# A change to a kernel

A Trainium2 kernel in Tile for eight cores. Each change is traced through the code before it is run; then its result is given, and at the end why.

## The inputs

From the reference program:

~~~python
kernel_name = 'mk_decoder_preln_d1_seqx_r8_529eca'
~~~

The reference program's inputs, by name, type and shape, before any split over the cores:

~~~text
x: bfloat16 [4, 256, 128]
ctx_1024: bfloat16 [4, 1601, 128]
L0_attn_w_attn: bfloat16 [384, 128]
L0_attn_b_attn: bfloat16 [384]
L0_attn_w_proj: bfloat16 [128, 128]
L0_attn_b_proj: bfloat16 [128]
L0_xattn_Wq: bfloat16 [128, 128]
L0_xattn_bq: bfloat16 [128]
L0_xattn_Wk: bfloat16 [128, 128]
L0_xattn_bk: bfloat16 [128]
L0_xattn_Wv: bfloat16 [128, 128]
L0_xattn_bv: bfloat16 [128]
L0_xattn_Wo: bfloat16 [128, 128]
L0_xattn_bo: bfloat16 [128]
L0_ffn_router_w: bfloat16 [128, 8]
L0_ffn_router_b: bfloat16 [8]
L0_ffn_routed_w1: bfloat16 [8, 128, 64]
L0_ffn_routed_w3: bfloat16 [8, 128, 64]
L0_ffn_routed_w2: bfloat16 [8, 64, 128]
L0_ffn_shared_w1: bfloat16 [2, 128, 64]
L0_ffn_shared_w3: bfloat16 [2, 128, 64]
L0_ffn_shared_w2: bfloat16 [2, 64, 128]
~~~

## The kernel

This version passes the check below. Lines that stand in the diff are not repeated here, as marked.

~~~python
import numpy as np
import ml_dtypes
import concourse.bass as bass
from concourse import mybir
BF = mybir.dt.bfloat16
F32 = mybir.dt.float32
ALU = mybir.AluOpType
ACTF = mybir.ActivationFunctionType
AX = mybir.AxisListType
D = 128
H = 16
HD = 8
# ... lines 13 to 19 stand in the diff
KEEP = 50
ISQ = 1.0 / float(np.sqrt(8.0))
GROUPS = [(24, 0, 0, 1), (40, 24, 0, 1), (64, 0, 1, 2)]
def input_shard_spec():
    return {
        "x": (("core_a", "core_b"), None, None),
        "ctx_1024": (("core_a", "core_b"), None, None),
    }
def _const_tables():
    a = np.zeros((8, 128, 384), np.float32)
    b = np.zeros((8, 128, 256 + 128 + 128 + 256 + 128 + 256), np.float32)
    t = np.arange(128)[:, None]
    j = np.arange(128)[None, :]
    for pid in range(8):
        par = pid % 2
        r = np.arange(64)
        tok = 2 * r + par
        strict = ((j < t) & (j > 0)).astype(np.float32)
        sel = (t == tok[None, :]).astype(np.float32)
        lneg = -(t < tok[None, :]).astype(np.float32)
        a[pid] = np.concatenate([np.eye(128), strict, sel, lneg], 1)
        first = np.ones((128, 128)) * (j > 0)
        smask1 = np.concatenate([first, (j < t).astype(np.float32)], 1)
        cz = (j > tok[:, None])
        def rows(m):
            o = np.zeros((128, m.shape[1]), np.float32)
            o[: m.shape[0]] = m
            return o
        pen0 = rows(cz[:24] * MASKED)
        pen1 = rows(cz[24:] * FAR)
        penb = rows(np.concatenate([np.zeros((64, 128)), cz * FAR], 1))
        eye = (j == tok[:, None])
        ney1 = rows((1 - eye[24:]) * MASKED)
        neyb = rows(np.concatenate([np.ones((64, 128)), 1 - eye], 1) * MASKED)
        b[pid] = np.concatenate([smask1, pen0, pen1, penb, ney1, neyb], 1)
    return a.astype(ml_dtypes.bfloat16), b.astype(ml_dtypes.bfloat16)
def kernel(tc, ins, outs):
    nc = tc.nc
    V, S, G, T, SP = nc.vector, nc.scalar, nc.gpsimd, nc.tensor, nc.sync
    out = outs[0]
    ta, tb = _const_tables()
    dca = nc.inline_tensor(ta, name="cst_a")
    dcb = nc.inline_tensor(tb, name="cst_b")
    from contextlib import ExitStack
# ... lines 64 to 80 stand in the diff
    S.dma_start(out=wa[:], in_=ins["L0_attn_w_attn"].rearrange("(c p) i -> p c i", p=128))
    pid = SP.partition_id()
    ca = cp.tile([128, 384], BF, name="ca")
# ... lines 84 to 89 stand in the diff
    S.dma_start(out=ctxr[:], in_=ins["ctx_1024"][0, 1536:1601, :])
# ... lines 91 to 131 stand in the diff
    w3 = cp.tile([128, 10, 64], BF, name="w3")
    w2 = cp.tile([128, 5, D], BF, name="w2")
    SP.dma_start(out=w1[:, 0:8, :], in_=ins["L0_ffn_routed_w1"].rearrange("e d h -> d e h"))
    SP.dma_start(out=w1[:, 8:10, :], in_=ins["L0_ffn_shared_w1"].rearrange("e d h -> d e h"))
    SP.dma_start(out=w3[:, 0:8, :], in_=ins["L0_ffn_routed_w3"].rearrange("e d h -> d e h"))
# ... lines 137 to 244 stand in the diff
        else:
            T.matmul(pf[:n, 0:128], lhsT=lneg[:, 0:n], rhs=s1[:, 0:128], start=True, stop=False)
# ... lines 247 to 304 stand in the diff
                    T.matmul(o, lhsT=s0[:], rhs=lr, start=False, stop=False)
                else:
# ... lines 307 to 429 stand in the diff
        cc.remote_dma_broadcast_einops(every[:], mine[:], remote_sem=recv, repeat="R p g f -> S p g R f")
        cc.wait_inc(recv, 16, acquire=[every[:]])
    ov = out[:, :, :].rearrange("b (r two) d -> r b (two d)", two=2)
    engs = [SP, S, SP]
    for gi, r0 in ((0, 0), (1, 24), (2, 64)):
        n = GROUPS[gi][0]
        engs[gi].dma_start(out=ov[r0:r0 + n], in_=every[:n, gi, :, :].rearrange("p (b two) d -> p b (two d)", two=2))
    es.close()
~~~

## The check

Each version is built for the chip and then run in the instruction-level simulator with its race detector on. The run must end, and the outputs must be finite and agree with the reference within bounds. A version can fail by a data race, a semaphore race, a deadlock, NaN or inf, wrong values, a read of memory that it has not written, or a refusal by the build. The simulator fills memory that was never written with NaN and refuses most reads of bytes that still belong to an earlier tile. Tile gives a tile its slot at its first write; tiles of one tag take their slots in the order in which the code first writes them, while other ready work may be reordered; a deadlock over slots is found when the kernel is built.

## Change 1, to the kernel above

~~~diff
--- before.py
+++ after.py
@@ -13,7 +13,7 @@
 NCTX = 1601
 NKT = 13
 EPS = 1e-5
-MASKED = -32768.0
+MASKED = -1.0e30
 FAR = -3.3e38
 TAKEN = -3.0e38
 PADV = -2.0e38
@@ -64,17 +64,32 @@
     es = ExitStack()
     cp = es.enter_context(tc.sbuf_pool(name="cp", bufs=1))
     wk = es.enter_context(tc.sbuf_pool(name="wk", bufs=2))
-    pp = es.enter_context(tc.sbuf_pool(name="pp", bufs=1))
     pb = es.enter_context(tc.sbuf_pool(name="pb", bufs=4))
     psc = es.enter_context(tc.psum_pool(name="psc", bufs=2))
     pso = es.enter_context(tc.psum_pool(name="pso", bufs=1))
-    psm = es.enter_context(tc.psum_pool(name="psm", bufs=3))
+    psx = es.enter_context(tc.psum_pool(name="psx", bufs=1))
+    pss = es.enter_context(tc.psum_pool(name="pss", bufs=2))
+    pools = {"c": (psc, 2), "o": (pso, 1), "x": (psx, 1), "s": (pss, 1)}
     def bc(ap, shape):
         return ap.to_broadcast(shape)
-    def misc(shape, dt=F32):
-        n = 512 if dt == F32 else 1024
-        t = psm.tile([128, n], dt, name="misc", tag="misc")
-        return t
+    def ps(tag, dt=F32):
+        pool, banks = pools[tag]
+        return pool.tile([128, banks * (512 if dt == F32 else 1024)], dt, name=f"ps_{tag}", tag=f"ps_{tag}")
+    hmask = cp.tile([128, H], F32, name="hmask")
+    G.memset(hmask[:], ISQ)
+    G.affine_select(out=hmask[:], in_=hmask[:], pattern=[[-HD, H]], compare_op=ALU.is_ge, fill=0.0, base=0, channel_multiplier=1)
+    G.affine_select(out=hmask[:], in_=hmask[:], pattern=[[HD, H]], compare_op=ALU.is_ge, fill=0.0, base=HD - 1, channel_multiplier=-1)
+    mhalf = cp.tile([128, 2], F32, name="mhalf")
+    G.memset(mhalf[:], -0.5)
+    brow = cp.tile([128, 7, D], BF, name="brow")
+    V.memset(brow[:], 0.0)
+    rrow = cp.tile([128, 8], BF, name="rrow")
+    V.memset(rrow[:], 0.0)
+    ones = cp.tile([128, 64], BF, name="ones")
+    V.memset(ones[:], 1.0)
+    negone = cp.tile([128, 64], BF, name="negone")
+    V.memset(negone[:], -1.0)
+    S.preload_act_table_set("exp_and_others")
     x_sb = cp.tile([128, 2, D], BF, name="x_sb")
     SP.dma_start(out=x_sb[:], in_=ins["x"][0].rearrange("(t p) d -> p t d", p=128))
     wa = cp.tile([128, 3, D], BF, name="wa")
@@ -84,6 +99,7 @@
     SP.dma_start(out=ca[:], in_=dca[bass.ds(pid, 1), :, :].rearrange("o p f -> (o p) f"))
     ident, smask0 = ca[:, 0:128], ca[:, 128:256]
     sel, lneg = ca[:, 256:320], ca[:, 320:384]
+    S.dma_start(out=brow[0:1, 0:3, :], in_=ins["L0_attn_b_attn"].rearrange("(o c d) -> o c d", o=1, c=3))
     ctxm = cp.tile([128, 12, D], BF, name="ctxm")
     SP.dma_start(out=ctxm[:], in_=ins["ctx_1024"][0, 0:1536, :].rearrange("(p k) d -> p k d", k=12))
     ctxr = cp.tile([65, D], BF, name="ctxr")
@@ -91,41 +107,37 @@
     wx = cp.tile([128, 5, D], BF, name="wx")
     SP.dma_start(out=wx[:, 0, :], in_=ins["L0_xattn_Wk"][:, :])
     SP.dma_start(out=wx[:, 1, :], in_=ins["L0_xattn_Wv"][:, :])
-    S.dma_start(out=wx[:, 2, :], in_=ins["L0_attn_w_proj"][:, :])
     cb = cp.tile([128, 1152], BF, name="cb")
     SP.dma_start(out=cb[:], in_=dcb[bass.ds(pid, 1), :, :].rearrange("o p f -> (o p) f"))
     smask1, pen0, pen1 = cb[:, 0:256], cb[:, 256:384], cb[:, 384:512]
     penb, ney1, neyb = cb[:, 512:768], cb[:, 768:896], cb[:, 896:1152]
+    SP.dma_start(out=wx[:, 2, :], in_=ins["L0_attn_w_proj"][:, :])
     SP.dma_start(out=wx[:, 3, :], in_=ins["L0_xattn_Wq"][:, :])
     SP.dma_start(out=wx[:, 4, :], in_=ins["L0_xattn_Wo"][:, :])
-    bcol = cp.tile([128, 6], BF, name="bcol")
-    ba = ins["L0_attn_b_attn"].rearrange("(c p) -> p c", p=128)
-    G.dma_start(out=bcol[:, 0:3], in_=ba)
-    for k, nm in enumerate(("L0_xattn_bq", "L0_xattn_bk", "L0_xattn_bv")):
-        G.dma_start(out=bcol[:, 3 + k:4 + k], in_=ins[nm].rearrange("(p o) -> p o", o=1))
-    brow = cp.tile([128, 2, D], BF, name="brow")
-    G.memset(brow[:], 0.0)
-    ones = cp.tile([128, 64], BF, name="ones")
-    G.memset(ones[:], 1.0)
-    negone = cp.tile([128, 64], BF, name="negone")
-    G.memset(negone[:], -1.0)
-    rrow = cp.tile([128, 8], BF, name="rrow")
-    G.memset(rrow[:], 0.0)
-    G.dma_start(out=brow[0:1, 0, :], in_=ins["L0_attn_b_proj"].rearrange("(o d) -> o d", o=1))
-    G.dma_start(out=brow[0:1, 1, :], in_=ins["L0_xattn_bo"].rearrange("(o d) -> o d", o=1))
+    for k, nm in ((3, "L0_xattn_bq"), (4, "L0_xattn_bk"), (5, "L0_xattn_bv"), (6, "L0_xattn_bo")):
+        G.dma_start(out=brow[0:1, k, :], in_=ins[nm].rearrange("(o d) -> o d", o=1))
+    prow = cp.tile([128, D], BF, name="prow")
+    G.memset(prow[:], 0.0)
+    G.dma_start(out=prow[0:1, :], in_=ins["L0_attn_b_proj"].rearrange("(o d) -> o d", o=1))
     G.dma_start(out=rrow[0:1, :], in_=ins["L0_ffn_router_b"].rearrange("(o d) -> o d", o=1))
-    hmask = cp.tile([128, H], F32, name="hmask")
-    G.memset(hmask[:], ISQ)
-    G.affine_select(out=hmask[:], in_=hmask[:], pattern=[[-HD, H]], compare_op=ALU.is_ge, fill=0.0, base=0, channel_multiplier=1)
-    G.affine_select(out=hmask[:], in_=hmask[:], pattern=[[HD, H]], compare_op=ALU.is_ge, fill=0.0, base=HD - 1, channel_multiplier=-1)
+    va = cp.tile([128, 2, 8, 17], BF, name="va")
+    G.memset(va[:, :, :, 16:17], 1.0)
+    vc = cp.tile([128, NKT, 8, 17], BF, name="vc")
+    G.memset(vc[:, :, :, 16:17], 1.0)
+    work, mk = {}, {}
+    for gi in (1, 2):
+        w = GROUPS[gi][3] * 128
+        work[gi] = cp.tile([128, w + 8], F32, name=f"work{gi}")
+        G.memset(work[gi][:, w:w + 8], PADV)
+        mk[gi] = cp.tile([128, w], BF, name=f"mk{gi}")
+        G.memset(mk[gi][:], 0.0)
+    mk[0] = pen0
     hm = {}
     for r in (4, 2):
         t = cp.tile([128, H // r, r], F32, name=f"hmx{r}")
         G.tensor_copy(t[:], hmask[:].rearrange("p (a r) -> p a r", r=r))
         o = cp.tile([128, r], F32, name=f"hm{r}")
-        V.tensor_reduce(o[:], t[:].rearrange("p a r -> p r a"), AX.X, ALU.max)
-        V.tensor_scalar(o[:], o[:], 0.0, None, ALU.is_gt)
-        hm[r] = o
+        hm[r] = (t, o)
     rw = cp.tile([128, 8], BF, name="rw")
     G.dma_start(out=rw[:], in_=ins["L0_ffn_router_w"][:, :])
     w1 = cp.tile([128, 10, 64], BF, name="w1")
@@ -137,108 +149,122 @@
     SP.dma_start(out=w3[:, 8:10, :], in_=ins["L0_ffn_shared_w3"].rearrange("e d h -> d e h"))
     SP.dma_start(out=w2[:, 0:4, :], in_=ins["L0_ffn_routed_w2"].rearrange("e h d -> (e h) d").rearrange("(a q) d -> q a d", q=128))
     SP.dma_start(out=w2[:, 4, :], in_=ins["L0_ffn_shared_w2"].rearrange("e h d -> (e h) d"))
-    def layernorm(src, n, t, name):
-        st = wk.tile([128, 6], F32, name="ln_st", tag="ln_st")
-        V.bn_stats(st[:n], src)
-        mv = wk.tile([128, 2], F32, name="ln_mv", tag="ln_mv")
-        V.bn_aggr(mv[:n], st[:n])
-        rs = wk.tile([128, 1], F32, name="ln_rs", tag="ln_rs")
-        S.activation(rs[:n], mv[:n, 1:2], ACTF.Ln, bias=epsc[:n], scale=1.0)
-        S.activation(rs[:n], rs[:n], ACTF.Exp, scale=-0.5)
+    identf = cp.tile([128, 64], F32, name="identf")
+    G.tensor_copy(identf[:], ident[:, 0:64])
+    def ln_stats(srcs, n):
+        k = len(srcs)
+        st = wk.tile([128, k, 6], F32, name="ln_st", tag="ln_st")
+        mv = wk.tile([128, k, 2], F32, name="ln_mv", tag="ln_mv")
+        for t, s in enumerate(srcs):
+            V.bn_stats(st[:n, t, :], s)
+            V.bn_aggr(mv[:n, t, :], st[:n, t, :])
+        rs = wk.tile([128, k], F32, name="ln_rs", tag="ln_rs")
+        G.tensor_scalar(rs[:n], mv[:n, :, 1], EPS, None, ALU.add)
+        G.tensor_tensor(rs[:n], rs[:n], mhalf[:n, 0:k], ALU.pow)
+        return mv, rs
+    def layernorm(src, n, name):
+        mv, rs = ln_stats([src], n)
         xn = wk.tile([128, D], BF, name=name, tag="xn")
-        V.tensor_scalar(xn[:n], src, mv[:n, 0:1], rs[:n], ALU.subtract, ALU.mult)
+        V.tensor_scalar(xn[:n], src, mv[:n, 0, 0:1], rs[:n, 0:1], ALU.subtract, ALU.mult)
         return xn
-    epsc = cp.tile([128, 1], F32, name="epsc")
-    V.memset(epsc[:], EPS)
-    S.preload_act_table_set("natural_log_exp_and_others")
-    xn1 = [layernorm(x_sb[:, t, :], 128, t, f"xn1_{t}") for t in range(2)]
-    pt = misc([128, 384], BF)
+    mv, rs = ln_stats([x_sb[:, 0, :], x_sb[:, 1, :]], 128)
+    xn1 = cp.tile([128, 2, D], BF, name="xn1")
+    for t in range(2):
+        V.tensor_scalar(xn1[:, t, :], x_sb[:, t, :], mv[:, t, 0:1], rs[:, t:t + 1], ALU.subtract, ALU.mult)
+    pt = ps("c", BF)
     for c in range(3):
         T.transpose(pt[:, c * 128:(c + 1) * 128], wa[:, c, :], ident)
     waT = cp.tile([128, 3, D], BF, name="waT")
     S.copy(waT[:].rearrange("p a b -> p (a b)"), pt[:, 0:384])
-    pt = misc([128, 256], BF)
+    bcf = cp.tile([128, 6], F32, name="bcf")
+    pbc = ps("s")
+    for c in range(3):
+        T.matmul(pbc[:, c:c + 1], lhsT=brow[:, c, :], rhs=ones[:, 0:1], start=True, stop=True)
+    S.copy(bcf[:, 0:3], pbc[:, 0:3])
+    pt = ps("x", BF)
     for t in range(2):
-        T.transpose(pt[:, t * 128:(t + 1) * 128], xn1[t][:], ident)
+        T.transpose(pt[:, t * 128:(t + 1) * 128], xn1[:, t, :], ident)
     xnT = cp.tile([128, 256], BF, name="xnT")
     V.tensor_copy(xnT[:], pt[:, 0:256])
-    po = misc([128, 128])
+    po = ps("s")
     for t in range(2):
-        T.matmul(po[:, t * 64:(t + 1) * 64], lhsT=xn1[t][:], rhs=sel, start=True, stop=True)
+        T.matmul(po[:, t * 64:(t + 1) * 64], lhsT=xn1[:, t, :], rhs=sel, start=True, stop=True)
     xnTo = cp.tile([128, 128], BF, name="xnTo")
     S.copy(xnTo[:], po[:, 0:128])
-    pq = misc([128, 256])
-    T.matmul(pq[:, 0:256], lhsT=waT[:, 0, :], rhs=xnT[:], start=True, stop=True)
-    pk = misc([128, 256])
-    T.matmul(pk[:, 0:256], lhsT=waT[:, 1, :], rhs=xnT[:], start=True, stop=True)
-    bcf = cp.tile([128, 6], F32, name="bcf")
-    V.tensor_copy(bcf[:], bcol[:])
+    pqk = ps("o")
+    T.matmul(pqk[:, 0:256], lhsT=waT[:, 1, :], rhs=xnT[:], start=True, stop=True)
+    T.matmul(pqk[:, 256:512], lhsT=waT[:, 0, :], rhs=xnT[:], start=True, stop=True)
+    pqo = ps("c")
+    T.matmul(pqo[:, 0:128], lhsT=waT[:, 0, :], rhs=xnTo[:], start=True, stop=True)
+    kT = cp.tile([128, 256], BF, name="kT")
+    S.activation(kT[:], pqk[:, 0:256], ACTF.Identity, bias=bcf[:, 1:2], scale=1.0)
     q0T = cp.tile([128, 256], BF, name="q0T")
-    V.tensor_scalar(q0T[:], pq[:, 0:256], bcf[:, 0:1], hmask[:, 0:1], ALU.add, ALU.mult)
-    kT = cp.tile([128, 256], BF, name="kT")
-    S.activation(kT[:], pk[:, 0:256], ACTF.Identity, bias=bcf[:, 1:2], scale=1.0)
-    pqo = misc([128, 128])
-    T.matmul(pqo[:, 0:128], lhsT=waT[:, 0, :], rhs=xnTo[:], start=True, stop=True)
-    ps = misc([128, 384])
-    T.matmul(ps[:, 0:128], lhsT=q0T[:, 0:128], rhs=kT[:, 0:128], start=True, stop=True)
-    T.matmul(ps[:, 128:384], lhsT=q0T[:, 128:256], rhs=kT[:], start=True, stop=True)
-    s0 = cp.tile([128, 128], BF, name="s0")
-    V.scalar_tensor_tensor(s0[:], ps[:, 0:128], 0.0, smask0, ALU.max, ALU.mult)
-    def build_bd(src_ps, bias, n, name):
-        bd = wk.tile([128, H, n], BF, name=name)
-        V.scalar_tensor_tensor(
+    V.tensor_scalar(q0T[:], pqk[:, 256:512], bcf[:, 0:1], hmask[:, 0:1], ALU.add, ALU.mult)
+    def build_bd(eng, src_ps, bias, n, name):
+        bd = cp.tile([128, H, n], BF, name=name)
+        if eng is G:
+            G.tensor_tensor(bd[:], bc(src_ps.unsqueeze(1), [128, H, n]), bc(hmask[:].unsqueeze(2), [128, H, n]), ALU.mult)
+            return bd
+        eng.scalar_tensor_tensor(
             bd[:], bc(src_ps.unsqueeze(1), [128, H, n]), bias,
             bc(hmask[:].unsqueeze(2), [128, H, n]), ALU.add, ALU.mult)
         return bd
     bds = [None] * 3
-    bds[0] = build_bd(pqo[:, 0:24], bcf[:, 0:1], 24, "bd0")
-    pv = misc([128, 256])
+    bds[0] = build_bd(V, pqo[:, 0:24], bcf[:, 0:1], 24, "bd0")
+    psr = ps("s")
+    T.matmul(psr[:, 0:128], lhsT=q0T[:, 0:128], rhs=kT[:, 0:128], start=True, stop=True)
+    T.matmul(psr[:, 128:384], lhsT=q0T[:, 128:256], rhs=kT[:], start=True, stop=True)
+    s0 = cp.tile([128, 128], BF, name="s0")
+    V.scalar_tensor_tensor(s0[:], psr[:, 0:128], 0.0, smask0, ALU.max, ALU.mult)
+    pv = ps("x")
     for t in range(2):
         T.matmul(pv[:, t * 128:(t + 1) * 128], lhsT=xnT[:, t * 128:(t + 1) * 128], rhs=waT[:, 2, :], start=True, stop=True)
-    va = cp.tile([128, 2, 8, 17], BF, name="va")
-    G.memset(va[:], 1.0)
     S.copy(va[:, :, :, 0:16], pv[:, 0:256].rearrange("p (t a b) -> p t a b", t=2, a=8))
-    bds[1] = build_bd(pqo[:, 24:64], bcf[:, 0:1], 40, "bd1")
     s1 = cp.tile([128, 256], BF, name="s1")
-    V.scalar_tensor_tensor(s1[:], ps[:, 128:384], 0.0, smask1, ALU.max, ALU.mult)
-    bds[2] = build_bd(pqo[:, 64:128], bcf[:, 0:1], 64, "bd2")
-    pt = misc([128, 640], BF)
-    for c in range(5):
-        T.transpose(pt[:, c * 128:(c + 1) * 128], wx[:, c, :], ident)
+    V.scalar_tensor_tensor(s1[:], psr[:, 128:384], 0.0, smask1, ALU.max, ALU.mult)
+    for r in (4, 2):
+        t, o = hm[r]
+        V.tensor_reduce(o[:], t[:].rearrange("p a r -> p r a"), AX.X, ALU.max)
+        V.tensor_scalar(o[:], o[:], 0.0, None, ALU.is_gt)
+    qoT = cp.tile([128, 104], F32, name="qoT")
+    V.tensor_scalar(qoT[:], pqo[:, 24:128], bcf[:, 0:1], None, ALU.add)
+    bds[1] = build_bd(G, qoT[:, 0:40], bcf[:, 0:1], 40, "bd1")
+    bds[2] = build_bd(G, qoT[:, 40:104], bcf[:, 0:1], 64, "bd2")
     wxT = cp.tile([128, 5, D], BF, name="wxT")
-    S.copy(wxT[:].rearrange("p a b -> p (a b)"), pt[:, 0:640])
     WkT, WvT, WpT, WqT, WoT = (wxT[:, c, :] for c in range(5))
-    ctxT = cp.tile([128, NKT * 128], BF, name="ctxT")
-    for a, b in ((0, 7), (7, 13)):
-        pt = misc([128, 1024], BF)
-        for k in range(a, b):
-            o = (k - a) * 128
-            if k < 12:
-                T.transpose(pt[:, o:o + 128], ctxm[:, k, :], ident)
-            else:
-                T.transpose(pt[:, o:o + 65], ctxr[:], ident[0:65, 0:65])
-        w = (b - a) * 128 if b < 13 else (b - a - 1) * 128 + 65
-        S.copy(ctxT[:, a * 128:a * 128 + w], pt[:, 0:w])
-    kcT = cp.tile([128, NKT * 128], BF, name="kcT")
-    for c in range(4):
-        a, b = c * 512, min(c * 512 + 512, NCTX)
-        pk = misc([128, 512])
-        T.matmul(pk[:, 0:b - a], lhsT=WkT, rhs=ctxT[:, a:b], start=True, stop=True)
-        S.activation(kcT[:, a:b], pk[:, 0:b - a], ACTF.Identity, bias=bcf[:, 4:5], scale=1.0)
-    vc = cp.tile([128, NKT, 8, 17], BF, name="vc")
-    G.memset(vc[:], 1.0)
-    for c in range(4):
-        tl = list(range(c * 4, min(c * 4 + 4, NKT)))
-        pv = misc([128, 512])
-        for i, k in enumerate(tl):
-            m = 128 if k < 12 else 65
-            T.matmul(pv[:m, i * 128:(i + 1) * 128], lhsT=ctxT[:, k * 128:k * 128 + m], rhs=WvT, start=True, stop=True)
-        m = 128 if tl[0] < 12 else 65
-        S.copy(vc[:m, tl[0]:tl[-1] + 1, :, 0:16], pv[:m, 0:len(tl) * 128].rearrange("p (t a b) -> p t a b", t=len(tl), a=8))
+    def attn_pv(po, ptile, n, vv, first, last, rows=128):
+        r = 4 if n <= 32 else 2
+        wv = (r // 2) * 17
+        for q in range(16 // r):
+            m = 128 if q * r * n + 128 <= 16 * n else r * n
+            T.matmul(po[:m, q * wv:(q + 1) * wv], lhsT=ptile[:rows, q * r * n:q * r * n + m],
+                     rhs=vv[:rows, q * (r // 2):(q + 1) * (r // 2), :].rearrange("p a b -> p (a b)"),
+                     start=(first and q == 0), stop=last, skip_group_check=True)
+    def attn_out(po, n, bv, wT, row, extras, tag):
+        r = 4 if n <= 32 else 2
+        rn = r * n
+        pr = po[:, 0:136].rearrange("p (a b) -> p a b", b=17)
+        rc = wk.tile([128, 8], F32, name="rc", tag="rc" + tag)
+        V.reciprocal(rc[:rn], pr[:rn, :, 16])
+        y = wk.tile([128, 8, 16], BF, name="y", tag="y" + tag)
+        V.tensor_tensor(y[:rn], pr[:rn, :, 0:16], bc(rc[:rn].unsqueeze(2), [rn, 8, 16]), ALU.mult)
+        pt = ps(tag, BF)
+        T.transpose(pt[:, 0:rn], y[:rn].rearrange("p a b -> p (a b)"), ident[:rn, :rn])
+        ym = wk.tile([128, r, n], BF, name="ym", tag="ym" + tag)
+        V.scalar_tensor_tensor(ym[:], pt[:, 0:rn].rearrange("p (r n) -> p r n", r=r), bv,
+                               bc(hm[r][1][:].unsqueeze(2), [128, r, n]), ALU.add, ALU.mult)
+        px = ps(tag)
+        T.matmul(px[:n, 0:D], lhsT=ones[:, 0:n], rhs=row, start=True, stop=False)
+        for l, rh in extras:
+            T.matmul(px[:n, 0:D], lhsT=l, rhs=rh, start=False, stop=False)
+        for m in range(r):
+            T.matmul(px[:n, 0:D], lhsT=ym[:, m, :], rhs=wT, start=False, stop=(m == r - 1))
+        return px
+    x1s, bdx = [None] * 3, [None] * 3
     def keep_mask(gi):
         n, off, tile_, kts = GROUPS[gi]
         w = kts * 128
-        pf = misc([128, 256])
+        pf = ps("s")
         if kts == 1:
             T.matmul(pf[:n, 0:128], lhsT=lneg[:, off:off + n], rhs=s0[:], start=True, stop=True)
             pen, ney = pen1, ney1
@@ -247,58 +273,27 @@
             T.matmul(pf[:n, 0:128], lhsT=negone[:, 0:n], rhs=s0[:], start=False, stop=True)
             T.matmul(pf[:n, 128:256], lhsT=lneg[:, 0:n], rhs=s1[:, 128:256], start=True, stop=True)
             pen, ney = penb, neyb
-        work = cp.tile([128, w + 8], F32, name=f"work{gi}")
-        G.memset(work[:, w:w + 8], PADV)
-        mk = cp.tile([128, w], BF, name=f"mk{gi}")
-        G.memset(mk[:], 0.0)
-        V.tensor_tensor(work[:n, 0:w], pf[:n, 0:w], pen[:n, :], ALU.add)
+        wr = work[gi]
+        V.tensor_tensor(wr[:n, 0:w], pf[:n, 0:w], pen[:n, :], ALU.add)
         for r in range((KEEP + 7) // 8):
             mx = wk.tile([128, 8], F32, name=f"mx{gi}", tag=f"mx{gi}")
-            V.max(mx[:n], work[:n])
+            V.max(mx[:n], wr[:n])
             left = KEEP - 8 * r
             if left < 8:
                 V.memset(mx[:n, left:8], PADV)
-            V.match_replace(work[:n], mx[:n], work[:n], TAKEN)
-        V.scalar_tensor_tensor(mk[:n, :], work[:n, 0:w], TAKEN, ney[:n, :], ALU.not_equal, ALU.mult)
-        return mk
-    def attn_pv(po, ptile, kt, n, vv, first, last, rows=128):
-        r = 4 if n <= 32 else 2
-        wv = (r // 2) * 17
-        for q in range(16 // r):
-            T.matmul(po[:, q * wv:(q + 1) * wv], lhsT=ptile[:rows, q * r * n:q * r * n + 128],
-                     rhs=vv[:rows, q * (r // 2):(q + 1) * (r // 2), :].rearrange("p a b -> p (a b)"),
-                     start=(first and q == 0), stop=last, skip_group_check=True)
-    def attn_out(po, n, bv, wT, brow_i, extra):
-        r = 4 if n <= 32 else 2
-        rn = r * n
-        pr = po[:, 0:136].rearrange("p (a b) -> p a b", b=17)
-        rc = wk.tile([128, 8], F32, name="rc", tag="rc")
-        V.reciprocal(rc[:rn], pr[:rn, :, 16])
-        y = wk.tile([128, 8, 16], BF, name="y", tag="y")
-        V.tensor_tensor(y[:rn], pr[:rn, :, 0:16], bc(rc[:rn].unsqueeze(2), [rn, 8, 16]), ALU.mult)
-        pt = misc([128, rn], BF)
-        T.transpose(pt[:, 0:rn], y[:rn].rearrange("p a b -> p (a b)"), ident[:rn, :rn])
-        ym = wk.tile([128, r, n], BF, name="ym", tag="ym")
-        V.scalar_tensor_tensor(ym[:], pt[:, 0:rn].rearrange("p (r n) -> p r n", r=r), bv,
-                               bc(hm[r][:].unsqueeze(2), [128, r, n]), ALU.add, ALU.mult)
-        px = misc([128, D])
-        T.matmul(px[:n, 0:D], lhsT=ones[:, 0:n], rhs=brow[:, brow_i, :], start=True, stop=False)
-        if extra is not None:
-            T.matmul(px[:n, 0:D], lhsT=extra[0], rhs=extra[1], start=False, stop=False)
-        for m in range(r):
-            T.matmul(px[:n, 0:D], lhsT=ym[:, m, :], rhs=wT, start=False, stop=(m == r - 1))
-        return px
-    def self_attn(gi, mk):
+            V.match_replace(wr[:n], mx[:n], wr[:n], TAKEN)
+        V.scalar_tensor_tensor(mk[gi][:n, :], wr[:n, 0:w], TAKEN, ney[:n, :], ALU.not_equal, ALU.mult)
+    def self_attn(gi):
         n, off, tile_, kts = GROUPS[gi]
         hb = 16 if n <= 32 else 8
         bd = bds[gi]
-        po = pso.tile([128, 512], F32, name="po", tag="po")
+        w = hb * n
         pts = []
         for kt in range(kts):
-            sc = psc.tile([128, 2, 512], F32, name="sc", tag="sc")
-            w = hb * n
+            pt = pb.tile([128, 16 * n], BF, name=f"psf{gi}", tag=f"psf{gi}")
             for b in range(16 // hb):
-                o = sc[:, b, 0:w]
+                sc = ps("s")
+                o = sc[:, 0:w]
                 T.matmul(o, lhsT=kT[:, kt * 128:(kt + 1) * 128], rhs=bd[:, b * hb:(b + 1) * hb, :], start=True, stop=False)
                 lr = bc(lneg[:, off:off + n].unsqueeze(1), [128, hb, n])
                 if kts == 1:
@@ -307,123 +302,159 @@
                     T.matmul(o, lhsT=s1[:, kt * 128:(kt + 1) * 128], rhs=lr, start=False, stop=False)
                     if kt == 0:
                         T.matmul(o, lhsT=s0[:], rhs=bc(negone[:, 0:n].unsqueeze(1), [128, hb, n]), start=False, stop=False)
-                T.matmul(o, lhsT=mk[:, kt * 128:(kt + 1) * 128], rhs=bc(ident[:, 0:n].unsqueeze(1), [128, hb, n]), start=False, stop=True)
-            pt = pb.tile([128, 16 * n + 64], BF, name=f"psf{gi}", tag=f"p{gi}")
-            G.memset(pt[:, 16 * n:], 0.0)
-            S.activation(pt[:, 0:16 * n].rearrange("p (b w) -> p b w", w=w), sc[:, 0:16 // hb, 0:w], ACTF.Exp)
+                T.matmul(o, lhsT=mk[gi][:, kt * 128:(kt + 1) * 128], rhs=bc(ident[:, 0:n].unsqueeze(1), [128, hb, n]), start=False, stop=True)
+                S.activation(pt[:, b * w:(b + 1) * w], o, ACTF.Exp)
             pts.append(pt)
+        po = ps("s")
         for kt in range(kts):
-            attn_pv(po, pts[kt], kt, n, va[:, kt], kt == 0, kt == kts - 1)
-        px = attn_out(po, n, bcf[:, 2:3], WpT, 0, (sel[:, off:off + n], x_sb[:, tile_, :]))
-        x1 = pp.tile([128, D], F32, name=f"x1_{gi}")
+            attn_pv(po, pts[kt], n, va[:, kt], kt == 0, kt == kts - 1)
+        px = attn_out(po, n, bcf[:, 2:3], WpT, prow[:], [(sel[:, off:off + n], x_sb[:, tile_, :])], "s")
+        xn = layernorm(px[:n, 0:D], n, "xn2")
+        x1 = cp.tile([128, D], F32, name=f"x1_{gi}")
         V.tensor_copy(x1[:n], px[:n, 0:D])
-        xn = layernorm(px[:n, 0:D], n, 0, "xn2")
-        pt = misc([128, n], BF)
+        x1s[gi] = x1
+        pt = ps("s", BF)
         T.transpose(pt[:, 0:n], xn[:n], ident[:n, :n])
         xt = wk.tile([128, n], BF, name="xt2", tag="xt2")
         V.tensor_copy(xt[:, 0:n], pt[:, 0:n])
-        pq = misc([128, n])
+        pq = ps("s")
         T.matmul(pq[:, 0:n], lhsT=WqT, rhs=xt[:, 0:n], start=True, stop=True)
-        bd2 = build_bd(pq[:, 0:n], bcf[:, 3:4], n, f"bdx{gi}")
-        return x1, bd2
-    def cross_attn(gi, bd, x1):
+        bdx[gi] = build_bd(V, pq[:, 0:n], bcf[:, 3:4], n, f"bdx{gi}")
+    ctxT = cp.tile([128, NKT * 128], BF, name="ctxT")
+    kcT = cp.tile([128, NKT * 128], BF, name="kcT")
+    def ctx_prep():
+        pt = ps("o", BF)
+        for c in range(5):
+            T.transpose(pt[:, c * 128:(c + 1) * 128], wx[:, c, :], ident)
+        S.copy(wxT[:].rearrange("p a b -> p (a b)"), pt[:, 0:640])
+        pt = ps("c", BF)
+        for k in range(NKT):
+            o = k * 128
+            if k < 12:
+                T.transpose(pt[:, o:o + 128], ctxm[:, k, :], ident)
+            else:
+                T.transpose(pt[:, o:o + 65], ctxr[:], ident[0:65, 0:65])
+            if k == 5:
+                S.copy(ctxT[:, 0:768], pt[:, 0:768])
+        S.copy(ctxT[:, 768:NCTX], pt[:, 768:NCTX])
+        pbc = ps("x")
+        for c in range(3):
+            T.matmul(pbc[:, c:c + 1], lhsT=brow[:, 3 + c, :], rhs=ones[:, 0:1], start=True, stop=True)
+        V.tensor_copy(bcf[:, 3:6], pbc[:, 0:3])
+        for a, b in ((0, 1024), (1024, NCTX)):
+            pk = ps("c")
+            for c in range(a, b, 512):
+                e = min(c + 512, b)
+                T.matmul(pk[:, c - a:e - a], lhsT=WkT, rhs=ctxT[:, c:e], start=True, stop=True)
+            S.activation(kcT[:, a:b], pk[:, 0:b - a], ACTF.Identity, bias=bcf[:, 4:5], scale=1.0)
+        for tl in (range(0, 7), range(7, 12), range(12, 13)):
+            pv = ps("c")
+            m = 128 if tl[0] < 12 else 65
+            for i, k in enumerate(tl):
+                T.matmul(pv[:m, i * 128:(i + 1) * 128], lhsT=ctxT[:, k * 128:k * 128 + m], rhs=WvT, start=True, stop=True)
+            S.copy(vc[:m, tl[0]:tl[-1] + 1, :, 0:16], pv[:m, 0:len(tl) * 128].rearrange("p (t a b) -> p t a b", t=len(tl), a=8))
+    def cross_attn(gi):
         n = GROUPS[gi][0]
+        bd = bdx[gi]
         hb = 16 if n <= 32 else 8
         nb = 16 // hb
         upt = 2 // nb
         w = hb * n
-        po = pso.tile([128, 512], F32, name="po", tag="po")
+        po = ps("o")
         pend = []
         def flush(keep):
             while len(pend) > keep:
                 kt, p, rows = pend.pop(0)
-                attn_pv(po, p, kt, n, vc[:, kt], kt == 0, kt == NKT - 1, rows)
+                attn_pv(po, p, n, vc[:, kt], kt == 0, kt == NKT - 1, rows)
         for k0 in range(0, NKT, upt):
             kk = list(range(k0, min(k0 + upt, NKT)))
             rows = 128 if kk[0] < 12 else 65
-            sc = psc.tile([128, 2, 512], F32, name="sc", tag="sc")
+            sc = ps("c")
             for i, k in enumerate(kk):
                 for b in range(nb):
-                    T.matmul(sc[:rows, i * nb + b, 0:w], lhsT=kcT[:, k * 128:k * 128 + rows],
+                    o = (i * nb + b) * 512
+                    T.matmul(sc[:rows, o:o + w], lhsT=kcT[:, k * 128:k * 128 + rows],
                              rhs=bd[:, b * hb:(b + 1) * hb, :], start=True, stop=True)
-            p = pb.tile([128, upt, 16 * n + 64], BF, name=f"px{gi}", tag=f"px{gi}")
-            G.memset(p[:, :, 16 * n:], 0.0)
-            nk = len(kk)
-            if nb == 2:
-                S.activation(p[:rows, 0, 0:16 * n].rearrange("p (b w) -> p b w", w=w), sc[:rows, :, 0:w], ACTF.Exp)
-            else:
-                S.activation(p[:rows, 0:nk, 0:16 * n], sc[:rows, 0:nk, 0:w], ACTF.Exp)
+            p = pb.tile([128, upt, 16 * n], BF, name=f"px{gi}", tag=f"px{gi}")
+            m = len(kk) * nb
+            S.activation(p[:rows, 0:len(kk), :].rearrange("p u (b w) -> p (u b) w", w=w),
+                         sc[:rows].rearrange("p (b w) -> p b w", w=512)[:, 0:m, 0:w], ACTF.Exp)
             flush(upt)
             for i, k in enumerate(kk):
                 pend.append((k, p[:, i, :], rows))
         flush(0)
-        px = attn_out(po, n, bcf[:, 5:6], WoT, 1, None)
-        x2 = pp.tile([128, D], F32, name=f"x2_{gi}")
-        V.tensor_tensor(x2[:n], px[:n, 0:D], x1[:n], ALU.add)
-        return x2
+        return po
+    def cross_out(gi, po):
+        n = GROUPS[gi][0]
+        px = attn_out(po, n, bcf[:, 5:6], WoT, brow[:, 6, :], [(identf[:n, 0:n], x1s[gi][:n])], "x")
+        return px
     mine = cp.tile([64, 3, D], BF, name="mine")
     G.memset(mine[:], 0.0)
-    def moe(gi, x2):
+    def moe(gi, px, tag):
         n = GROUPS[gi][0]
-        xn = layernorm(x2[:n], n, 0, "xn3")
-        pt = misc([128, n], BF)
+        xn = layernorm(px[:n, 0:D], n, "xn3")
+        x2 = cp.tile([128, D], F32, name=f"x2_{gi}")
+        S.copy(x2[:n], px[:n, 0:D])
+        pt = ps(tag, BF)
         T.transpose(pt[:, 0:n], xn[:n], ident[:n, :n])
         xt = wk.tile([128, n], BF, name="xt3", tag="xt3")
         V.tensor_copy(xt[:, 0:n], pt[:, 0:n])
-        pl = misc([128, 8])
+        if tag == "x" and n <= 40:
+            pa = ps("x")
+            pl, p1, p3 = pa[:, 0:8], pa[:, 8:8 + 5 * n], pa[:, 8 + 5 * n:8 + 10 * n]
+        else:
+            pa, pb_ = ps("c"), ps("c")
+            pl, p1, p3 = pa[:, 0:8], pa[:, 512:512 + 5 * n], pb_[:, 0:5 * n]
         T.matmul(pl[:n, 0:8], lhsT=ones[:, 0:n], rhs=rrow[:], start=True, stop=False)
         T.matmul(pl[:n, 0:8], lhsT=xt[:, 0:n], rhs=rw[:], start=False, stop=True)
-        p1 = misc([128, 5 * n])
-        p3 = misc([128, 5 * n])
         for a in range(5):
             T.matmul(p1[:, a * n:(a + 1) * n], lhsT=w1[:, 2 * a:2 * a + 2, :].rearrange("p a b -> p (a b)"), rhs=xt[:, 0:n], start=True, stop=True)
         for a in range(5):
             T.matmul(p3[:, a * n:(a + 1) * n], lhsT=w3[:, 2 * a:2 * a + 2, :].rearrange("p a b -> p (a b)"), rhs=xt[:, 0:n], start=True, stop=True)
-        lg = wk.tile([128, 8], F32, name="lg", tag="lg")
-        V.tensor_copy(lg[:n], pl[:n, 0:8])
-        work = wk.tile([128, 16], F32, name="rwk", tag="rwk")
-        G.memset(work[:, 8:16], PADV)
+        th = wk.tile([128, 5 * n], F32, name="th", tag="th")
+        S.activation(th[:, 0:5 * n], p1[:, 0:5 * n], ACTF.Tanh, scale=0.5)
+        lg = wk.tile([128, 16], F32, name="lg", tag="lg")
+        V.tensor_copy(lg[:n, 0:8], pl[:n, 0:8])
         mx = wk.tile([128, 8], F32, name="rmx", tag="rmx")
-        V.max(mx[:n], lg[:n])
+        V.max(mx[:n], lg[:n, 0:8])
         nm = wk.tile([128, 1], F32, name="rnm", tag="rnm")
         V.tensor_scalar(nm[:n], mx[:n, 0:1], -1.0, None, ALU.mult)
+        ge = wk.tile([128, 8], F32, name="rge", tag="rge")
+        S.activation(ge[:n], lg[:n, 0:8], ACTF.Exp, bias=nm[:n], scale=1.0)
         V.memset(mx[:n, 2:8], PADV)
-        V.tensor_copy(work[:n, 0:8], lg[:n])
-        V.match_replace(work[:n], mx[:n], work[:n], TAKEN)
-        ge = wk.tile([128, 8], F32, name="rge", tag="rge")
-        S.activation(ge[:n], lg[:n], ACTF.Exp, bias=nm[:n], scale=1.0)
+        V.match_replace(lg[:n, 8:16], mx[:n], lg[:n, 0:8], TAKEN)
         gs = wk.tile([128, 1], F32, name="rgs", tag="rgs")
-        V.scalar_tensor_tensor(ge[:n], work[:n, 0:8], TAKEN, ge[:n], ALU.is_equal, ALU.mult, accum_out=gs[:n])
+        V.scalar_tensor_tensor(ge[:n], lg[:n, 8:16], TAKEN, ge[:n], ALU.is_equal, ALU.mult, accum_out=gs[:n])
         V.reciprocal(gs[:n], gs[:n])
         gt = wk.tile([128, 8, 64], BF, name="rgt", tag="rgt")
-        V.tensor_scalar(gt[:n], bc(ge[:n].unsqueeze(2), [n, 8, 64]), gs[:n], None, ALU.mult)
-        ex = wk.tile([128, 5 * n], F32, name="ex", tag="ex")
-        S.activation(ex[:, 0:5 * n], p1[:, 0:5 * n], ACTF.Exp, scale=-1.0)
+        S.activation(gt[:n], bc(ge[:n].unsqueeze(2), [n, 8, 64]), ACTF.Copy, scale=gs[:n])
         sl = wk.tile([128, 5 * n], F32, name="sl", tag="sl")
-        V.tensor_scalar(sl[:, 0:5 * n], ex[:, 0:5 * n], 1.0, None, ALU.add)
-        V.reciprocal(sl[:, 0:5 * n], sl[:, 0:5 * n])
-        V.tensor_tensor(sl[:, 0:5 * n], sl[:, 0:5 * n], p1[:, 0:5 * n], ALU.mult)
+        V.scalar_tensor_tensor(sl[:, 0:5 * n], th[:, 0:5 * n], 1.0, p1[:, 0:5 * n], ALU.add, ALU.mult)
         hh = wk.tile([128, 5 * n], BF, name="hh", tag="hh")
-        V.tensor_tensor(hh[:, 0:5 * n], sl[:, 0:5 * n], p3[:, 0:5 * n], ALU.mult)
-        pg = misc([128, 4 * n])
+        V.scalar_tensor_tensor(hh[:, 0:5 * n], sl[:, 0:5 * n], 0.5, p3[:, 0:5 * n], ALU.mult, ALU.mult)
+        pg = ps(tag)
         for a in range(4):
             T.matmul(pg[:, a * n:(a + 1) * n], lhsT=gt[:n, 2 * a:2 * a + 2, :].rearrange("p a b -> p (a b)"), rhs=ident[:n, 0:n], start=True, stop=True)
         V.tensor_tensor(hh[:, 0:4 * n], hh[:, 0:4 * n], pg[:, 0:4 * n], ALU.mult)
-        py = misc([128, D])
-        for a in range(5):
-            T.matmul(py[:n, 0:D], lhsT=hh[:, a * n:(a + 1) * n], rhs=w2[:, a, :], start=(a == 0), stop=(a == 4))
+        py = ps(tag)
+        for i, a in enumerate((4, 0, 1, 2, 3)):
+            T.matmul(py[:n, 0:D], lhsT=hh[:, a * n:(a + 1) * n], rhs=w2[:, a, :], start=(i == 0), stop=(i == 4))
         V.tensor_tensor(mine[:n, gi, :], py[:n, 0:D], x2[:n], ALU.add)
-    st0 = self_attn(0, pen0)
-    mk1 = keep_mask(1)
-    x2 = cross_attn(0, st0[1], st0[0])
-    st1 = self_attn(1, mk1)
-    mk2 = keep_mask(2)
-    moe(0, x2)
-    x2 = cross_attn(1, st1[1], st1[0])
-    st2 = self_attn(2, mk2)
-    moe(1, x2)
-    x2 = cross_attn(2, st2[1], st2[0])
-    moe(2, x2)
+    self_attn(0)
+    ctx_prep()
+    keep_mask(1)
+    self_attn(1)
+    keep_mask(2)
+    self_attn(2)
+    po0 = cross_attn(0)
+    px0 = cross_out(0, po0)
+    po1 = cross_attn(1)
+    moe(0, px0, "x")
+    px1 = cross_out(1, po1)
+    po2 = cross_attn(2)
+    moe(1, px1, "x")
+    px2 = cross_out(2, po2)
+    moe(2, px2, "c")
     every = cp.tile([64, 3, 8, D], BF, name="every")
     with tc.collective(replica_groups=[list(range(8))], shared_outs=[every[:]], sems=1) as cc:
         (recv,) = cc.sems
~~~

### Trace

1. The diff, in its order.
   - `MASKED` becomes -1e30.
   - Pools: `pp` and `psm` go. `psx` and `pss` come. `ps(tag)` hands out tags `ps_c`, `ps_o`, `ps_x`, `ps_s`. `hmask`, `mhalf`, `brow`, `rrow`, `ones`, `negone` move up.
   - Biases: rows in `brow` replace `bcol`, and `prow` is new. `bcf` is filled through matmuls.
   - `va`, `vc`, `work`, `mk`, `hm` are prepared early. `identf` is new.
   - Layernorm: `ln_stats` uses a power on GpSimd.
   - Front: `pqk`, `pqo`, `psr`, `qoT`; `build_bd` takes an engine. The copy into `wxT` leaves the top level.
   - `attn_pv`, `attn_out`, `keep_mask`, `self_attn`, `cross_attn` and `moe` are rewritten. `ctx_prep` and `cross_out` are new. The calls at the end are reordered.

2. PSUM space. `psc` has 2 buffers of 2 banks, which is 4. `pso` is 1, `psx` is 1, `pss` is 2. The total is 8 banks, and the Trainium skill's page on PSUM gives 8 per partition. It fits exactly.

3. Mask constants. Does -1e30 overflow bf16? Its range equals fp32's, and -3.3e38 stays in range too. In `mk`, 1 times -1e30 is finite, and zeros of `ident` times it give zero. `Exp` then returns 0. Each row keeps its own diagonal entry, because `ney` (for group 0, `pen0`) is zero there. Closed.

4. `attn_pv` without the padding of 64 columns. For n=24, r=4: q=0 reads columns 0 to 127, q=2 reads 192 to 319, and q=3 would end at 416 > 384, so `m` = 96. For n=40, r=2: q=6 ends at 608, and q=7 would end at 688 > 640, so `m` = 80. For n=64, q=7 ends at 1024 exactly. Only q=0 carries `start`, with 128 rows, so all four quadrants' bits are cleared; later column blocks overwrite and then accumulate. Only `pr[:rn]` is read. Closed.

5. Layernorm. `mv[:n, :, 1]` is [n, k], `rs` is [n, k], `mhalf` has 2 columns, and k is 2 or 1. All operands of the GpSimd instructions lie in SBUF. The Trainium skill does not say whether GpSimd accepts `ALU.pow`; nothing printed refuses it.

6. `build_bd(G, qoT...)`. GpSimd cannot touch PSUM. `qoT` is SBUF, written by `V.tensor_scalar(qoT[:], pqo[:, 24:128], bcf[:, 0:1], None, ALU.add)`, so the bias is already in. Columns 0:40 and 40:104 match groups 1 and 2. Legal.

7. `bcf` columns 0:3. `brow` is set to zero, row 0 receives the bias, and `lhsT=brow[:, c, :]`, `rhs=ones[:, 0:1]` sums over partitions to the bias column. `S.copy(bcf[:, 0:3], pbc[:, 0:3])` precedes the readers of columns 0 and 1. Column 2 is read by `self_attn` later. Columns 3:6 have one writer: `V.tensor_copy(bcf[:, 3:6], pbc[:, 0:3])`, inside `ctx_prep`.

8. Slots of `ps_s` in `attn_out`: `po` has one slot, `pt` the other, and `px` takes the slot of `po` after `reciprocal` and the product into `y`. The later `pt` and `pq` follow readers that the code puts before them. In `moe` with tag "x", `px` is read by the statistics, the normalisation and `S.copy(x2[:n], ...)` before `pt` is written, so one buffer suffices. `pa` holds 8+10*40 = 408 columns of 512. For group 2, `pt`, `pa`, `pb_` alternate on the two `ps_c` slots without a cycle. Closed.

9. Who writes `wxT` before its first reader? The tile is made at top level:
   `wxT = cp.tile([128, 5, D], BF, name="wxT")`
   `WkT, WvT, WpT, WqT, WoT = (wxT[:, c, :] for c in range(5))`
   These are views only. The line `S.copy(wxT[:].rearrange("p a b -> p (a b)"), pt[:, 0:640])` that stood between them is removed. The only remaining writer is the same copy in the body of `ctx_prep`, which runs only when called. The calls are:
   `self_attn(0)`
   `ctx_prep()`
   So `self_attn(0)` is traced first.

10. The path through `self_attn(0)`, n=24, kts=1. Scores use `kT`, `bds[0]`, `s0`, `lneg`, `pen0`, all written earlier. Then `px = attn_out(po, n, bcf[:, 2:3], WpT, prow[:], ...)` runs, for m = 0..3, `T.matmul(px[:n, 0:D], lhsT=ym[:, m, :], rhs=wT, ...)` with `wT` = `wxT[:, 2, :]`. No instruction before it in the code has written any byte of `wxT`. After that `T.matmul(pq[:, 0:n], lhsT=WqT, ...)` reads `wxT[:, 3, :]`, and `build_bd(V, pq[:, 0:n], bcf[:, 3:4], ...)` reads a `bcf` column that also has no writer yet.

11. Could the scheduler mend this by putting the copy first? Dependencies are taken from the order in which accesses are traced. The read is traced first, so the later copy into `wxT` becomes a write after a read and must follow the matmul. No edge makes the matmul wait for the copy. Could an unprinted line write `wxT`? The change's hunks show every altered line, and the old sole writer is shown removed. A previous user of those bytes does not help either, since `wxT` is a fresh tile in a pool with `bufs=1`. The read is certain on every schedule.

12. Remaining places. `ctx_prep` writes 1601 columns of `pt` in `ps_c`; no transpose straddles column 1024, and the first copy of 768 columns is ordered against later transposes of the same bank. `identf` and `x1s` are both fp32 and written before `cross_out`. `vc`'s column 16 is set early, and `vc`'s other columns before `cross_attn`. Nothing further is found.

13. Forecast. The reads of `WpT`, `WqT` and `bcf[:, 3:4]` in `self_attn(0)` precede their only writes in `ctx_prep`. The first met is the projection matmul on `wxT[:, 2, :]`, a read of memory never written. If it were let through, NaN would follow from it, but the read itself is refused or flagged first. A slot for `wxT` is only given at its first write, so the build may also be where it stops.

Verdict before the run: it reads memory that it has not written, or goes out of bounds (chance of passing: 3 in 100).

### Result

The version read memory that it had not written, or went out of bounds.

~~~text
concourse.bass_interp.WorkerFailure: Worker process crashed during simulation: 1 (exit code 1), 2 (exit code 1), 3 (exit code 1), 4 (exit code 1), 5 (exit code 1), 6 (exit code 1), 7 (exit code 1), 8 (exit code 1)
Worker 1 raised RuntimeError: Attempt to read data for sbuf tensor wxT_256 (id: 51) accessed memory that's uninitialized
(The other workers' errors are in this exception's `raised`, and on stderr.)
~~~

## Trying a fix

Steps 9 to 11 found this fault: the `wxT` that the message names is the tile whose only writer sits in `ctx_prep`. Step 10 found the same slip on `bcf[:, 3:4]`. Calling `ctx_prep` before `self_attn(0)` supplies both writes before their readers and keeps the moved preparation intact.

~~~diff
--- before.py
+++ after.py
@@ -441,6 +441,6 @@
             T.matmul(py[:n, 0:D], lhsT=hh[:, a * n:(a + 1) * n], rhs=w2[:, a, :], start=(i == 0), stop=(i == 4))
         V.tensor_tensor(mine[:n, gi, :], py[:n, 0:D], x2[:n], ALU.add)
+    ctx_prep()
     self_attn(0)
-    ctx_prep()
     keep_mask(1)
     self_attn(1)
~~~

`ctx_prep` needs only weights, context, biases, `ident` and `ones`, so nothing it reads comes from `self_attn(0)`. The swap adds no tile. Its tags `ps_o`, `ps_c` and `ps_x` follow `pqk`, `pqo` and `pv`, whose readers are already traced, while `self_attn(0)` takes only `ps_s`, so no slot cycle arises. What remains is a fault hidden so far, such as the power on GpSimd or the numerical bounds; neither looks likely. Chance of passing: 85 in 100.

The patched version passed the check.

The run confirms that putting `ctx_prep()` before `self_attn(0)` clears the refused read and that no further fault shows in this check; the patched version was not run on a chip. The patch cures the fault: the writers of `wxT` and `bcf[:, 3:6]` are now traced before their readers. It gives up the change's placing of `self_attn(0)` ahead of the context work. Moving only those two writers out of `ctx_prep`, to top level, is another place to mend.

## Why change 1 failed

Tile takes dependencies from traced order, so a write traced after a read cannot supply that read. Before the change, `wxT` and `bcf` were both filled at top level, ahead of the attention calls. The deciding rule, that the simulator refuses unwritten memory, comes from the check. By the code's order, a chip would multiply by whatever bytes lay there, so it would be harmed too (not run).

The trace in hindsight. The forecast was right; steps 9 to 11 decided it. Step 1 is wrong in a detail: it lists `mhalf` among the tiles that move up, but the change adds it. Step 13's "the build may also be where it stops" was an open doubt; the simulator, not the build, reported the fault. Step 5 left open whether GpSimd accepts `ALU.pow`; the patched version keeps that line and passed, which settles it for this check only.

To carry over. When a change moves a tile's only writer into a helper function but leaves views of the tile at top level, compare the helper's call position with every call that reads those views, and do the same for other values the helper writes.
